# A change to a kernel

A Trainium2 kernel in raw Bass. Each change is traced through the code before it is run; then its result is given, and at the end why.

## The inputs

The reference program's inputs, by name, type and shape:

~~~text
L0_attn_a_x: float32 [4, 1024, 128]
L0_attn_a_Wk: float32 [128, 128]
L0_attn_a_Wq: float32 [128, 128]
L0_attn_a_Wv: float32 [128, 128]
L0_attn_a_Wo: float32 [128, 128]
L0_attn_a_bo: float32 [128]
L0_attn_a_kln_w: float32 [8]
L0_attn_a_kln_b: float32 [8]
L0_attn_a_qln_w: float32 [8]
L0_attn_a_qln_b: float32 [8]
L0_attn_b_ternary_factor_u: float32 [1024, 128]
L0_attn_b_ternary_factor_v: float32 [1024, 128]
L0_ffn_ln1_g: float32 [128]
L0_ffn_ln1_b: float32 [128]
L0_ffn_attn_w: float32 [128, 128]
L0_ffn_ln2_g: float32 [128]
L0_ffn_ln2_b: float32 [128]
L0_ffn_gate_w: float32 [8, 128]
L0_ffn_gate_proj: float32 [8, 512, 128]
L0_ffn_up_proj: float32 [8, 512, 128]
L0_ffn_down_proj: float32 [8, 128, 512]
~~~

## The kernel

This version passes the check below. Parts that the changes do not touch are left out, as marked.

~~~python
# ... lines 1 to 4 stand in the diff
F32R = mybir.dt.float32r
BF16 = mybir.dt.bfloat16
U32 = mybir.dt.uint32
I32 = mybir.dt.int32
ALU = mybir.AluOpType
ACT = mybir.ActivationFunctionType
AX = mybir.AxisListType
P = 128
BATCH, SEQ, DIM = 4, 1024, 128
TILES = SEQ // P
ALL = BATCH * TILES
HALF = 512
EPS = 1e-5
HEADS, HD = 16, 8
GROUP = 4
GROUPS = HEADS // GROUP
STACK = P // GROUP
# ... lines 22 to 24 left out
EXPERTS, INTER = 8, 512
BLOCKS = INTER // P
UNITS = EXPERTS * BLOCKS
GTOK = 4
TOP = 2
UNROLL = 8
HALVES = 2
HALF_NB = -(-(TOP * ALL // HALVES + EXPERTS - 1) // UNROLL) * UNROLL
NB = HALVES * HALF_NB
AHEAD = 6
# ... lines 35 to 39 left out
class Link:
    def __init__(self, eng, sem, base=0):
        self.eng, self.sem, self.base, self.n = eng, sem, base, 0
    def __call__(self, ins):
        self.n += 1
        ins.then_inc(self.sem, 1)
        self.eng.wait_ge(self.sem, self.base + self.n)
def row_moments(dve, link, stats, mean, spread, work, tiles, spread_twice=None):
# ... lines 48 to 50 left out
    link(dve.scalar_tensor_tensor(out=work, in0=work, scalar=0.25, in1=work, op0=ALU.mult, op1=ALU.mult))
    link(dve.tensor_tensor(spread, stats[:, 0:tiles, 2], stats[:, 0:tiles, 5], ALU.add))
    link(dve.scalar_tensor_tensor(out=spread, in0=spread, scalar=1.0 / DIM, in1=work, op0=ALU.mult, op1=ALU.add))
# ... lines 54 to 61 left out
def clear_semaphores(nc, sems):
    with nc.Block() as block:
        @block.gpsimd
        def _(pool):
            numbers = sorted(s.num for s in sems)
            while numbers:
# ... lines 68 to 70 left out
                pool.sem_clear(range(numbers[0], numbers[0] + n))
                del numbers[:n]
def setup_phase(nc, d, k):
    with ExitStack() as ctx, ExitStack() as phase:
        def sb(name, shape, dt=F32):
            return ctx.enter_context(nc.sbuf_tensor(name, shape, dt))
        sems = []
        def sem(name):
            sems.append(ctx.enter_context(nc.semaphore(name)))
            return sems[-1]
# ... lines 81 to 87 left out
        x_in, attn_in, small_in, vec_in, col_in = (
            sem(n) for n in ("x_in", "attn_in", "small_in", "vec_in", "col_in"))
        ident_zero, ident_done, consts_done, ones_done, ident16_done, vec_full, small_full, copied = (
            sem(n) for n in ("ident_zero", "ident_done", "consts_done", "ones_done", "ident16_done", "vec_full", "small_full", "copied"))
        below_ones, below_done, clear_zero, rows_counted, row_doubled = (
            sem(n) for n in ("below_ones", "below_done", "clear_zero", "rows_counted", "row_doubled"))
        centre, apart_zero, other_zero = (sem(n) for n in ("centre", "apart_zero", "other_zero"))
# ... lines 95 to 97 left out
        def _(sp):
# ... lines 99 to 108 left out
            sp.dma_start(small_raw[0:EXPERTS, 1, :], d["gate_w"]).then_inc(small_in, 16)
# ... lines 110 to 115 left out
        def _(act):
            act.wait_ge(small_full, 1)
            act.copy(k["attn_wT"][:, :], small_turned[:, 0:DIM])
            act.copy(k["gate_wT"][:, :], small_turned[:, DIM:DIM + EXPERTS]).then_inc(copied, 1)
        @block.gpsimd
        def _(pool):
# ... lines 122 to 139 left out
        def _(dve):
# ... lines 141 to 153 left out
            dve.tensor_reduce(head_sums[:, :], by_head, AX.X, ALU.add).then_inc(centre, 1)
# ... lines 155 to 159 left out
            dve.tensor_scalar(row_twice[:, :], row_numbers[:, 0:1], 2.0, None, ALU.mult).then_inc(row_doubled, 1)
# ... lines 161 to 166 left out
        def _(pe):
# ... lines 168 to 173 left out
            pe.transpose(small_turned[:, DIM:DIM + EXPERTS], small_raw[0:EXPERTS, 1, :],
                         k["ident"][0:EXPERTS, 0:EXPERTS]).then_inc(small_full, 1)
# ... lines 176 to 181 left out
def attention_phase(nc, d, k):
    RINGS = 6
    HALVES_OF = 2
    HALF_T = TILES // HALVES_OF
    SCORE_UNITS, MAX_UNITS = 38, 39
# ... lines 187 to 190 left out
    with ExitStack() as ctx, ExitStack() as phase:
        def sb(name, shape, dt=F32):
            return ctx.enter_context(nc.sbuf_tensor(name, shape, dt))
        sems = []
        def sem(name):
            sems.append(ctx.enter_context(nc.semaphore(name)))
            return sems[-1]
# ... lines 198 to 220 left out
        x_in, rows_clear, link_sem, var_ready, dev_ready, z_ready, stack_ready, shift_ready = (
            sem(n) for n in ("a_x_in", "a_rows_clear", "a_link", "a_var_ready", "a_dev_ready", "a_z_ready", "a_stack_ready", "a_shift_ready"))
        squares_ready, rstd_ready, scaled_done, affine_done, v_ready = (
            sem(n) for n in ("a_squares_ready", "a_rstd_ready", "a_scaled_done", "a_affine_done", "a_v_ready"))
        first_var, first_dev, rounded = sem("a_first_var"), sem("a_first_dev"), sem("a_rounded")
        unit_full, kept, weighed, o_free, k_spread = (sem(n) for n in ("a_unit_full", "a_kept", "a_weighed", "a_o_free", "a_k_spread"))
        unit_free = [sem(f"a_unit_free{i}") for i in range(RINGS)]
# ... lines 228 to 249 left out
        SCORES, MAXES = list(score_units()), list(max_units())
# ... lines 251 to 256 left out
        def sequence(g, prev, prep, follows):
            first_stack = 4 if g == GROUPS - 1 else 0
            begin, end, made = PLACE[first_stack + 4], 36, 0
            for i in range(SCORE_UNITS):
# ... lines 261 to 272 left out
                if follows and begin <= i <= end:
                    upto = -(-MAX_UNITS * (i - begin + 1) // (end - begin + 1))
# ... lines 275 to 340 left out
        def _(sp):
# ... lines 342 to 375 left out
        def _(pe):
# ... lines 377 to 397 left out
            def maxima_unit(u, G, g, n, stacks=()):
                qt, h, heads, k0, k1, masked, _ = MAXES[n]
# ... lines 400 to 511 left out
        def _(act):
# ... lines 513 to 603 left out
        def _(pool):
            def square(nb, a, heads=slice(0, HEADS)):
                one = qk[:, :, a, heads, :]
                pool.tensor_tensor(qk_sq[:, a, :, heads, :], one, one, ALU.mult).then_inc(squares_ready, 1)
            def affine(nb, a, heads=slice(0, HEADS)):
# ... lines 609 to 611 left out
                pool.tensor_tensor(one, one, qk_rstd[:, a, :, heads].unsqueeze(3).broadcast_to(rows), ALU.mult).then_inc(scaled_done, 1)
                for i in range(2):
                    w = k["ln_rows"][:, (2 * a + i) * HD:(2 * a + i + 1) * HD].unsqueeze(1).unsqueeze(1).broadcast_to(rows)
                    pool.wait_ge(scaled_done, 4 * nb + 2 * (1 - a) + i + 1)
                    pool.tensor_tensor(one, one, w, (ALU.mult, ALU.add)[i]).then_inc((scaled_done, affine_done)[i], 1)
# ... lines 617 to 629 left out
            def keep(u, G, j, made):
                u.wait_emptied(pool, made)
                pool.tensor_tensor(steps[:, j:j + 1], ones_column, ones_column, ALU.add)
                mine = prob[j % 2][:, :, j * P:(j + 1) * P]
# ... lines 634 to 678 left out
        def _(dve):
# ... lines 680 to 695 left out
            def square_sums(link, nb, heads=slice(0, HEADS)):
# ... lines 697 to 701 left out
                dve.tensor_scalar(var, var, 1.0 / HD, EPS, ALU.mult, ALU.add).then_inc(var_ready, 1)
            def head_rstd(nb, heads=slice(0, HEADS)):
                dve.wait_ge(dev_ready, 2 * nb + 2)
                dve.reciprocal(qk_rstd[:, :, :, heads], qk_dev[:, :, :, heads]).then_inc(rstd_ready, 1)
            def first_group(u, link):
# ... lines 707 to 718 left out
                dve.tensor_scalar(var, var, 1.0 / HD, EPS, ALU.mult, ALU.add).then_inc(first_var, 1)
# ... lines 720 to 742 left out
            def maxima_unit(u, n):
                qt, h, heads, k0, k1, _, part = MAXES[n]
# ... lines 745 to 748 left out
            def shift(u, link, g, n, made):
                u.wait_emptied(dve, made)
                mine, heads = slice(n * HALF_T, (n + 1) * HALF_T), slice(g * GROUP, (g + 1) * GROUP)
# ... lines 752 to 755 left out
                dve.scalar_tensor_tensor(out=lo.bitcast(F32R), in0=maxima[:, mine, :, 0], scalar=-1.0, in1=hi,
                                         op0=ALU.mult, op1=ALU.subtract).then_inc(shift_ready, 1)
            def normalise(u, link, g, n):
                src = u.next()
                u.wait_full(dve)
                mine = slice(n * HALF_T, (n + 1) * HALF_T)
                o = src[:, :].rearrange("p (t h s) -> p t h s", t=HALF_T, s=STACK)
                link(dve.reciprocal(o_den[:, mine, :], o[:, :, :, HD]))
                dve.tensor_tensor(o_tok[:, mine, g * GROUP:(g + 1) * GROUP, :], o[:, :, :, 0:HD],
                                  o_den[:, mine, :].unsqueeze(3).broadcast_to([P, HALF_T, GROUP, HD]), ALU.mult).then_inc(u.free(), 1)
            def add_out(u, link, b, n):
# ... lines 767 to 770 left out
                dve.tensor_tensor(proj[:, n * HALF_T:(n + 1) * HALF_T, :], o, bo, ALU.add).then_inc(u.free(), 1)
# ... lines 772 to 842 left out
def moe_phase(nc, d, k, name, first_time, out_dram=None):
    GROUPS_ALL = ALL // GTOK
    HALF_GROUPS = GROUPS_ALL // HALVES
    COLS = GTOK * DIM
    DOWNS = EXPERTS
    CHUNKS = 3 * EXPERTS
    RAWS = 12
    FACTOR_PARTS = CH * DIM // HALF
# ... lines 851 to 857 stand in the diff
            return ctx.enter_context(nc.sbuf_tensor(f"{name}_{n}", shape, dt))
        sems = []
        def sem(n):
            sems.append(ctx.enter_context(nc.semaphore(f"{name}_{n}")))
            return sems[-1]
        def pair(n):
            return [ctx.enter_context(nc.psum_tensor(f"{name}_{n}{i}", [P, HALF], F32)) for i in range(2)]
# ... lines 865 to 869 left out
        logits, pick, other, chosen = (sb(n, [P, ALL, EXPERTS]) for n in ("logits", "pick", "other", "chosen"))
        count0, count1, place = (sb(n, [P, HALF_TILES, EXPERTS]) for n in ("count0", "count1", "place"))
        rank = sb("rank", [P, EXPERTS])
        blocks_int = sb("blocks_int", [P, EXPERTS], U32)
        blocks, first0, first1 = (sb(n, [P, EXPERTS]) for n in ("blocks", "first0", "first1"))
        at_block = sb("at_block", [P, HALF_NB, EXPERTS])
# ... lines 876 to 878 left out
        best, second, first_at = (sb(n, [P, ALL]) for n in ("best", "second", "first_at"))
        ratio, share = k["ratio"], k["share"]
        raw = [k[n][:, i * HALF:(i + 1) * HALF] for n in ("uv", "uvT") for i in range(FACTOR_PARTS)]
        raw += [sb(f"raw{i}", [P, HALF])[:, :] for i in range(RAWS - len(raw))]
        w_hi, w_lo = ([sb(f"w_{part}{i}", [P, UNITS * P], F32R) for i in range(2)] for part in ("hi", "lo"))
        w_down = sb("w_down", [P, UNITS * DIM])
        t_rows = [sb(f"t_rows{i}", [P, ROW]) for i in range(UNROLL)]
        goes_to = [sb(f"goes_to{i}", [P, 1], U32) for i in range(UNROLL)]
        t32 = [sb(f"t32{i}", [P, P]) for i in range(2)]
        t_hi, t_lo = ([sb(f"{n}{i}", [P, P], F32R) for i in range(2)] for n in ("t_hi", "t_lo"))
        silu = [sb(f"silu{i}", [P, HALF]) for i in range(2)]
        inner = [sb(f"inner{i}", [P, HALF]) for i in range(2)]
        innerT = [sb(f"innerT{i}", [P, HALF]) for i in range(2)]
        y_rows = [sb(f"y_rows{i}", [P, DIM]) for i in range(RING)]
        sent_rows, back_rows = k["sent_rows", name], k["back_rows"]
        landing = [h[:, :], norm_all[:, :, :].rearrange("p t e -> p (t e)")]
        norm, normT = inner, silu
        gate, up, out = pair("gate"), pair("up"), pair("out")
# ... lines 897 to 902 stand in the diff
        link_sem, stats_done, var_ready, dev_ready, scale_ready = (
            sem(n) for n in ("link", "stats_done", "var_ready", "dev_ready", "scale_ready"))
        y_done, norm_ready, turn_full, normT_ready, product_full, product_free = (
            sem(n) for n in ("y_done", "norm_ready", "turn_full", "normT_ready", "product_full", "product_free"))
        norm_kept, gap_ready, ratio_ready = (sem(n) for n in ("norm_kept", "gap_ready", "ratio_ready"))
        chosen_ready, counts_full, places_ready, table_ready, x_summed = (
            sem(n) for n in ("chosen_ready", "counts_full", "places_ready", "table_ready", "x_summed"))
        sent, scattered = (k[n, name] for n in ("sent", "scattered"))
        sems.extend(sent)
        if not first_time:
            sems.extend(scattered)
        loaded = [sem(f"loaded{i}") for i in range(UNROLL)]
        t_turned, t32_ready, goes_ready, t_hi_ready, t_lo_ready, gate_full, up_full, inner_turned, y_full, y_ready = (
            sem(n) for n in ("t_turned", "t32_ready", "goes_ready", "t_hi_ready", "t_lo_ready", "gate_full", "up_full",
                             "inner_turned", "y_full", "y_ready"))
        silu_ready, inner_ready, innerT_ready = (
            [sem(f"{n}{i}") for i in range(2)] for n in ("silu_ready", "inner_ready", "innerT_ready"))
        landed = [sem(f"landed{g}") for g in range(GROUPS_ALL)]
        first_added, token_done = sem("first_added"), sem("token_done")
        out_stored = sem("out_stored")
        factors_in, factors_scaled, factors_turned = (sem(n) for n in ("factors_in", "factors_scaled", "factors_turned"))
# ... lines 924 to 931 left out
        def beside(a, turn_no, g):
# ... lines 933 to 940 left out
        def tiles(a):
            return slice(a * HALF_TILES, (a + 1) * HALF_TILES)
        def half(b):
            it, i = b
            return it * (UNROLL // 2) + i // 2
        def number(b):
            it, i = b
            return it * UNROLL + i
        def ring(b):
            it, i = b
            return it * (UNROLL // RING) + i // RING
        def earlier(b, n):
            it, i = b
            return (it, i - n)
        @block.sync
        def _(sp):
            for c in range(CHUNKS):
                e, mat, _ = chunk(c)
# ... lines 959 to 961 left out
                    ins = sp.dma_start(raw[c % RAWS][:, :], d["down_proj"][e])
                else:
                    ins = sp.dma_start(raw[c % RAWS][:, :].rearrange("p (n h) -> p n h", h=DIM),
                                       d[("gate_proj", "up_proj")[mat]][e].rearrange("(n p) h -> p n h", p=P))
                ins.then_inc(raw_in[c % RAWS], 16)
            def load(n, a, slot):
# ... lines 968 to 973 stand in the diff
            def bring_back(a):
                sp.wait_ge(x_summed, GROUPS_ALL)
                for s in scattered:
                    sp.wait_ge(s, 16 * (a + 1) * (HALF_NB // RING))
                rows = back_rows[a][0:TOP * HALF_TILES * P, :].rearrange("(t p n) e -> p t n e", p=P, n=TOP)
                for g in range(HALF_GROUPS):
                    sp.dma_start(landing[a][:, g * TOP * COLS:(g + 1) * TOP * COLS].rearrange("p (t n e) -> p t n e", n=TOP, e=DIM),
                                 rows[:, g * GTOK:(g + 1) * GTOK, :, :]).then_inc(landed[a * HALF_GROUPS + g], 16)
            sp.wait_ge(sent[0], 16 * SENT)
            for n in range(UNROLL):
                load(n, 0, n)
            steps = NB // UNROLL
            crossing = HALF_STEPS - 1
# ... lines 987 to 993 stand in the diff
                    sp.dma_start(factors[rows], d[src].rearrange("(c r) z -> r c z", r=RANK)).then_inc(factors_in, 16)
            body(crossing, [0 if i + AHEAD < UNROLL else 1 for i in range(UNROLL)])
            body(crossing + 1, [1] * UNROLL)
            bring_back(0)
            with sp.Fori(crossing + 2, steps - 1) as it:
                body(it, [1] * UNROLL)
            body(steps - 1, [1 if i + AHEAD < UNROLL else None for i in range(UNROLL)])
            sp.wait_ge(goes_ready, NB - UNROLL + 1)
            load(HALF_NB, 1, 0)
# ... lines 1003 to 1010 left out
            if out_dram is not None:
# ... lines 1012 to 1014 left out
                sp.wait_ge(out_stored, 16 * GROUPS_ALL)
        @block.tensor
        def _(pe):
# ... lines 1018 to 1026 left out
            def head(a, turn_no):
                w = k[("attn_wT", "gate_wT")[turn_no]]
                cols = w.shape[1]
# ... lines 1030 to 1041 left out
                mine = groups(a)
                turn_group(mine[0])
                for i, g in enumerate(mine):
# ... lines 1045 to 1054 left out
                    for c in beside(a, turn_no, i):
                        turn_weight(c)
            def count(a):
                pe.wait_ge(chosen_ready, a + 1)
                flat = chosen[:, tiles(a), :].rearrange("p t e -> p (t e)")
                pe.matmul(tally[a][:, 0:FLAT], k["below"][:, :], flat, start=True, stop=True)
                pe.matmul(tally[a][:, FLAT:2 * FLAT], k["ones"][:, :], flat, start=True, stop=True)
                pe.matmul(tally[a][:, 2 * FLAT:2 * FLAT + P], k["ones"][:, :], k["below"][:, :], start=True, stop=True).then_inc(counts_full, 1)
            head(0, 0)
            head(0, 1)
            for c in range(DOWNS // 2):
                turn_weight(c)
            count(0)
            for c in range(DOWNS // 2, DOWNS):
                turn_weight(c)
            head(1, 0)
            head(1, 1)
# ... lines 1072 to 1078 stand in the diff
            def products(to, w, e, i):
                cols = ds(e * INTER, INTER)
                pe.matmul(to[:, :], t_lo[i][:, :], w_hi[w][:, cols], start=True, stop=False)
                pe.matmul(to[:, :], t_hi[i][:, :], w_hi[w][:, cols], start=False, stop=False)
                return pe.matmul(to[:, :], t_hi[i][:, :], w_lo[w][:, cols], start=False, stop=True)
            def turn_inner(b, fresh):
                p = b[1] % 2
# ... lines 1086 to 1102 left out
            def body(it, first):
                experts = {i: expert((it, i)) for i in ((0,) if first else (-3, 0))}
                for i in range(UNROLL):
                    b, p, e = (it, i), i % 2, experts[i]
                    if not (first and i < 2):
                        turn_inner(earlier(b, 2), first and i < 4)
                    if not (first and i < 3):
                        down(earlier(b, 3), experts[i - 3], first and i < 4)
                    pe.wait_ge(t32_ready, number(b) + 1)
                    turn_rows((it, i + 1))
                    pe.wait_ge(t_lo_ready, number(b) + 1)
                    if not (first and i < 2):
                        pe.wait_ge(silu_ready[p], half(b))
                    products(gate[p], 0, e, p).then_inc(gate_full, 1)
                    if not (first and i < 2):
                        pe.wait_ge(inner_ready[p], half(b))
                    products(up[p], 1, e, p).then_inc(up_full, 1)
                    if not first and i < 2:
                        experts[i - 2] = expert((it, i - 2))
                    if i + 1 < UNROLL:
# ... lines 1123 to 1129 stand in the diff
                turn_inner(earlier(end, n), False)
                down(earlier(end, n + 1), expert(earlier(end, n + 1)), False)
            down(earlier(end, 1), expert(earlier(end, 1)), False)
            if first_time:
                pe.wait_ge(factors_scaled, 1)
                for i in range(FACTOR_PARTS):
                    for j in range(HALF // DIM):
                        at = i * HALF + j * DIM
# ... lines 1138 to 1140 left out
        def _(act):
# ... lines 1142 to 1153 left out
            def weight_high(c):
                _, mat, cols = chunk(c)
                act.wait_ge(weight_full, c + 1)
                if mat == 2:
                    act.copy(w_down[:, cols], out[c % 2][:, :]).then_inc(down_taken, 1)
                else:
                    act.copy(w_hi[mat][:, cols], out[c % 2][:, :]).then_inc(weight_hi, 1)
            def head(a, turn_no):
# ... lines 1162 to 1164 left out
                mine = groups(a)
# ... lines 1166 to 1182 left out
            act.wait_ge(gap_ready, 1)
            act.activation(ratio[:, :], second[:, :], ACT.Exp).then_inc(ratio_ready, 1)
# ... lines 1185 to 1195 left out
            def body(it, first):
                for i in range(UNROLL):
                    b, p = (it, i), i % 2
                    high_rows((it, i + 1), first and i < 1)
                    act.wait_ge(gate_full, number(b) + 1)
                    if not (first and i < 2):
                        act.wait_ge(inner_ready[p], half(b))
                    act.activation(silu[p][:, :], gate[p][:, :], ACT.Silu).then_inc(silu_ready[p], 1)
                    if not (first and i < 1):
                        copy_turned(earlier(b, 1), first and i < 3)
# ... lines 1206 to 1215 left out
        def _(pool):
            pool.wait_ge(scale_ready, 1)
            for g in range(GROUPS_ALL):
                for t in range(GTOK):
                    at = g * GTOK + t
                    ins = pool.tensor_scalar(h[:, at * DIM:(at + 1) * DIM], k["x"][:, at * DIM:(at + 1) * DIM], mean[:, at:at + 1],
                                             rstd[:, at:at + 1], ALU.subtract, ALU.mult)
                ins.then_inc(y_done, 1)
            def send(a, j):
                t, n = a * HALF_TILES + j // TOP, j % TOP
                pool.indirect_dma_start(sent_rows[a][:, :], bass.IndirectOffsetOnAxis(ap=row_of[:, n, t:t + 1], axis=0),
                                        norm_all[:, t, :], None).then_inc(sent[a], 16)
            def scatter(n):
                pool.wait_ge(y_ready, n + 1)
                pool.indirect_dma_start(back_rows[n // HALF_NB][:, :], bass.IndirectOffsetOnAxis(ap=goes_to[n % UNROLL][:, :], axis=0),
                                        y_rows[n % RING][:, :], None).then_inc(scattered[n % RING], 16)
# ... lines 1232 to 1248 stand in the diff
        def _(dve):
            link = Link(dve, link_sem)
            for e in range(EXPERTS):
                ins = dve.memset(rank[:, e:e + 1], float(EXPERTS - e))
            link(ins)
            dve.memset(code_of[:, NB:NB + 1], 0.0)
# ... lines 1255 to 1261 left out
            def weight_low(c):
                e, mat, cols = chunk(c)
                dve.wait_ge(weight_hi, c - DOWNS + 1)
                dve.tensor_tensor(w_lo[mat][:, cols], out[c % 2][:, :], w_hi[mat][:, cols].bitcast(F32), ALU.subtract).then_inc(weight_free, 1)
            def first_head(a):
                for i, g in enumerate(groups(a)):
# ... lines 1268 to 1270 left out
                    mine = h[:, g * COLS:(g + 1) * COLS]
                    dve.tensor_tensor(mine, mine, up[g % 2][:, :], ALU.add).then_inc(product_free, 1)
# ... lines 1273 to 1280 left out
                row_moments(dve, link, k["stats"][:, tiles(a), :], mean2[:, :], spread2[:, :], work2[:, :], HALF_TILES).then_inc(var_ready, 1)
# ... lines 1282 to 1284 left out
            def second_head(a):
                for i, g in enumerate(groups(a)):
                    for t in range(GTOK):
                        at, mine = g * GTOK + t, i * GTOK + t
                        ins = dve.tensor_scalar(norm_all[:, at, 0:DIM], h[:, at * DIM:(at + 1) * DIM], mean2[:, mine:mine + 1],
                                                rstd2[:, mine:mine + 1], ALU.subtract, ALU.mult)
                    ins.then_inc(norm_kept, 1)
                for i, g in enumerate(groups(a)):
                    dve.wait_ge(product_full, step_of(a, 1, g) + 1)
                    dve.tensor_copy(flat_logits[:, g * GTOK * EXPERTS:(g + 1) * GTOK * EXPERTS],
                                    up[g % 2][:, 0:GTOK * EXPERTS]).then_inc(product_free, 1)
                    for c in beside(a, 1, i):
                        weight_low(c)
                dve.wait_ge(product_free, step_of(a, 1, g) + 1)
            def over_experts(column):
                return column.unsqueeze(2).broadcast_to([P, HALF_TILES, EXPERTS])
            def pick_first(dst, values, top, at):
                link(dve.tensor_reduce(top, values, AX.X, ALU.max))
                link(dve.tensor_tensor(dst, values, over_experts(top), ALU.is_equal))
                ranks = rank[:, :].unsqueeze(1).broadcast_to([P, HALF_TILES, EXPERTS])
# ... lines 1305 to 1352 stand in the diff
            dve.wait_ge(dev_ready, 1)
            link(dve.reciprocal(rstd[:, :], dev[:, :]))
            dve.scalar_tensor_tensor(out=away[:, :], in0=mean[:, :], scalar=-1.0, in1=rstd[:, ALL:2 * ALL],
                                     op0=ALU.mult, op1=ALU.mult).then_inc(scale_ready, 1)
# ... lines 1357 to 1369 stand in the diff
                if not fresh:
                    dve.wait_ge(t_lo_ready, number(b) - 1)
                dve.tensor_scalar(t32[p][:, :], t_turn[:, 0:P], k["ln_cols"][:, 2:3], k["ln_cols"][:, 3:4],
                                  ALU.mult, ALU.add).then_inc(t32_ready, 1)
                dve.scalar_tensor_tensor(out=goes_to[slot][:, :], in0=t_rows[slot][:, DIM + 1:DIM + 2], scalar=code_of[:, ds(number(b), 1)],
                                         in1=t_rows[slot][:, DIM:DIM + 1], op0=ALU.not_equal, op1=ALU.add).then_inc(goes_ready, 1)
                dve.wait_ge(t_hi_ready, number(b) + 1)
                dve.tensor_tensor(t_lo[p][:, :], t32[p][:, :], t_hi[p][:, :].bitcast(F32), ALU.subtract).then_inc(t_lo_ready, 1)
            def result(b, fresh):
# ... lines 1379 to 1381 left out
                dve.tensor_copy(y_rows[b[1] % RING][:, :], y_ps[:, 0:DIM]).then_inc(y_ready, 1)
            def add_choice(a, at, t, n):
                xs = k["x"][:, ds(t * DIM, DIM)]
                if n:
                    dve.wait_ge(first_added, t + 1)
                dve.scalar_tensor_tensor(out=xs, in0=landing[a][:, ds((TOP * at + n) * DIM, DIM)], scalar=(share, ratio)[n][:, ds(t, 1)],
                                         in1=xs, op0=ALU.mult, op1=ALU.add).then_inc((first_added, token_done)[n], 1)
# ... lines 1389 to 1398 stand in the diff
                        dve.wait_ge(inner_turned, number(b) - 1)
# ... lines 1400 to 1405 stand in the diff
                            for g in groups(0):
                                dve.wait_ge(landed[g], 16)
                        add_choice(0, t, t, i % 2)
# ... lines 1409 to 1415 stand in the diff
                body(it, False, True)
            for n in (2, 1):
                result((NB // UNROLL, -n), False)
            if first_time:
                dve.wait_ge(factors_in, 32)
                dve.tensor_scalar(k["uv"][:, :], k["uv"][:, :], MSG_SCALE, None, ALU.mult).then_inc(factors_scaled, 1)
# ... lines 1422 to 1429 left out
def message_phase(nc, k):
    PAIRS = TILES // 2
    SIDE = TILES // 2
    MOVES = 16
    CHANNELS = BATCH * CH
    LATE = ALL // HALVES
    GROUPS_LATE = (ALL - LATE) // GTOK
    ADDING = {(0, 0): 0, (0, 1): 1, (0, CH - 1): 2, (1, 0): 3}
    with ExitStack() as ctx, ExitStack() as phase:
        def sb(n, shape, dt=F32):
            return ctx.enter_context(nc.sbuf_tensor(f"m_{n}", shape, dt))
        sems = []
        def sem(n):
            sems.append(ctx.enter_context(nc.semaphore(f"m_{n}")))
            return sems[-1]
        def ps(n, width):
            return ctx.enter_context(nc.psum_tensor(f"m_{n}", [P, width], F32))
# ... lines 1447 to 1466 left out
        link_sem, var_ready, dev_ready, z_ready, z_full, zT_high, zT_ready = (
            sem(n) for n in ("link", "var_ready", "dev_ready", "z_ready", "z_full", "zT_high", "zT_ready"))
        w_high, w_ready, uv_full, uv_taken, lo_ready, tok_full, tok_taken = (
            sem(n) for n in ("w_high", "w_ready", "uv_full", "uv_taken", "lo_ready", "tok_full", "tok_taken"))
        f_full, sig_ready, p2_done, turn_ready, p1_done = (
            sem(n) for n in ("f_full", "sig_ready", "p2_done", "turn_ready", "p1_done"))
        v2_taken, v1_taken, fin_w_ready, fin_full, msg_added, msg_full, x_added = (
            sem(n) for n in ("v2_taken", "v1_taken", "fin_w_ready", "fin_full", "msg_added", "msg_full", "x_added"))
        factors_swapped, v2_high, v1_high, fin_copied, fin_high = (
            sem(n) for n in ("factors_swapped", "v2_high", "v1_high", "fin_copied", "fin_high"))
        first_added, token_done = sem("first_added"), sem("token_done")
        landed = [sem(f"landed{i}") for i in range(2)]
        scattered = k["scattered", "f1"]
        sems.extend(scattered)
        swapped = [sem(f"swapped{i}") for i in range(2)]
        shuffled = [sem(f"shuffled{g}") for g in range(2)]
# ... lines 1483 to 1498 left out
        def first(n):
# ... lines 1500 to 1505 left out
        def _(sp):
            for to, of in ((slice(0, RANK), slice(RANK, P)), (slice(RANK, P), slice(0, RANK))):
                sp.dma_start(swapped_uv[to, :], k["uv"][of, :]).then_inc(factors_swapped, 16)
            def swap(m, p):
# ... lines 1510 to 1512 left out
                sp.dma_start(dst[RANK:P, :, HALF:SEQ].bitcast(F32), src[0:RANK, :, HALF:SEQ].bitcast(F32)).then_inc(swapped[p], 16)
# ... lines 1514 to 1522 left out
            for s in scattered:
                sp.wait_ge(s, 16 * HALVES * (HALF_NB // RING))
            for g in range(2):
                bring_back(g)
            def body(b, c, n, p):
                if b == 0 and at(c, CH - 2):
                    sp.wait_ge(token_done, 2 * GTOK)
                    for g in range(2, GROUPS_LATE):
                        bring_back(g)
                sp.wait_ge(turn_ready, 8 * n + 4)
                shuffle(n, 0, range(2))
                if not final(n):
                    swap(n + 1, 1 - p)
                shuffle(n, 0, range(2, 4))
                sp.wait_ge(turn_ready, 8 * n + 8)
                shuffle(n, 1, range(4))
            channels(sp, body)
        @block.tensor
        def _(pe):
# ... lines 1542 to 1549 left out
            def factors(m, p, b, c):
# ... lines 1551 to 1553 left out
                for i in range(2):
                    if not (isinstance(m, int) and m < 3):
                        pe.wait_ge(msg_added, 2 * (m - 3) + i + 1)
                    cols = slice(i * HALF, (i + 1) * HALF)
                    pe.matmul(unit[i][:, :], w_lo[p][:, :], zT_hi[:, cols], start=True, stop=False)
                    pe.matmul(unit[i][:, :], w_hi[p][:, :], zT_hi[:, cols], start=False, stop=False)
                    pe.matmul(unit[i][:, :], w_hi[p][:, :], zT_lo[:, cols], start=False, stop=True).then_inc(uv_full, 1)
# ... lines 1561 to 1566 left out
            def forces(n, j, p):
# ... lines 1568 to 1571 left out
                for lhs, rhs, start, stop in ((0, 1, True, False), (1, 1, False, False), (1, 0, False, True)):
                    for h in range(2):
                        cols = slice(h * HALF, (h + 1) * HALF)
# ... lines 1575 to 1624 left out
            def body(b, c, n, p):
                forces(n, 0, p)
                if not first(n):
                    onto_targets(n - 1, 3, 1 - p)
                    onto_sources(n - 1, 0, 1 - p)
                forces(n, 1, p)
                onto_targets(n, 0, p)
                if not final(n):
                    factors(n + 1, 1 - p, b + (1 if at(c, CH - 1) else 0), (c + 1) % CH if isinstance(c, int) else c + 1)
                forces(n, 2, p)
                onto_targets(n, 1, p)
                if not first(n):
                    onto_sources(n - 1, 1, 1 - p)
                if at(c, 1) and b:
                    turn_message(b - 1)
                    pe.wait_ge(x_added, 2 * b)
                if not final(n):
                    by_token(n + 1)
                forces(n, 3, p)
                onto_targets(n, 2, p)
                if not first(n):
                    if final(n):
                        message(n - 1, msg_added, 2 * (n - 2) + 1)
                    else:
                        message(n - 1, tok_taken, 2 * (n + 1) + 1)
                if at(c, CH - 2) and b + 1 < BATCH:
                    turn_z(b + 1)
# ... lines 1652 to 1658 left out
        def _(act):
            def deviation(i):
                mine = slice(i * LATE, (i + 1) * LATE)
                act.wait_ge(var_ready, i + 1)
                act.activation(dev[:, mine], spread[:, mine], ACT.Sqrt).then_inc(dev_ready, 1)
# ... lines 1664 to 1668 left out
            def empty_factors(m, p):
                if not first(m):
                    act.wait_ge(lo_ready, m)
                for i in range(2):
                    cols = slice(i * HALF, (i + 1) * HALF)
                    act.wait_ge(uv_full, 2 * m + i + 1)
                    act.copy(uv32[:, cols], unit[i][:, :])
                    act.copy(own_hi[p][:, cols], unit[i][:, :]).then_inc(uv_taken, 1)
# ... lines 1677 to 1692 left out
            def high_sources(n, g):
                act.wait_ge(p1_done, 2 * n + g + 1)
                cols = slice(g * 2 * P, (g + 1) * 2 * P)
                act.copy(v1T_hi[:, cols], v1_ps[:, cols]).then_inc(v1_high, 1)
# ... lines 1697 to 1699 left out
            def body(b, c, n, p):
                if b == 1 and at(c, CH - 2):
                    deviation(1)
                sigmoids(n, 0)
                if not first(n):
                    high_targets(n - 1)
                    high_sources(n - 1, 0)
                sigmoids(n, 1)
                if not final(n):
                    empty_factors(n + 1, 1 - p)
                sigmoids(n, 2)
                if not first(n):
                    high_sources(n - 1, 1)
                if not final(n):
                    empty_tokens(n + 1, 1 - p)
                sigmoids(n, 3)
                if at(c, CH - 2) and b + 1 < BATCH:
                    high_z(b + 1)
# ... lines 1718 to 1722 left out
        def _(pool):
            def low_factors(m, p):
                pool.wait_ge(uv_taken, 2 * m + 2)
                pool.tensor_tensor(own_lo[p][:, :], uv32[:, :], own_hi[p][:, :].bitcast(F32), ALU.subtract).then_inc(lo_ready, 1)
            def message_weights(n, c):
# ... lines 1728 to 1732 left out
                pool.tensor_tensor(fin_hi[:, :, :], fin_w[:, :, :], k["ones"][:, :].unsqueeze(1).broadcast_to([P, 2, DIM]), ALU.mult).then_inc(fin_high, 1)
# ... lines 1734 to 1737 left out
            def body(b, c, n, p):
                if not first(n):
                    message_weights(n - 1, (c - 1) % CH if isinstance(c, int) else c - 1)
                if not final(n):
                    low_factors(n + 1, 1 - p)
# ... lines 1743 to 1745 left out
        def _(dve):
            flat_stats = k["stats"][:, :, :].rearrange("p t s -> p (t s)")
            link = Link(dve, link_sem)
            def moments(i):
                mine = slice(i * LATE, (i + 1) * LATE)
                row_moments(dve, link, k["stats"][:, mine, :], mean[:, mine], spread[:, mine], work[:, mine], LATE).then_inc(var_ready, 1)
            def scale(i):
                mine = slice(i * LATE, (i + 1) * LATE)
                dve.wait_ge(dev_ready, i + 1)
                link(dve.reciprocal(rstd[:, mine], dev[:, mine]))
            def add_experts(g, i):
                dve.wait_ge(landed[g % 2], 16 * (g // 2 + 1))
                done = g * GTOK + 2 * i
# ... lines 1759 to 1764 left out
                        dve.scalar_tensor_tensor(out=xs, in0=landing[g % 2][:, 2 * i + t, n, :], scalar=k[("share", "ratio")[n]][:, token:token + 1],
                                                 in1=xs, op0=ALU.mult, op1=ALU.add).then_inc((first_added, token_done)[n], 1)
# ... lines 1767 to 1805 left out
            def empty_sources(n, g):
                dve.wait_ge(v1_high, 2 * n + g + 1)
                cols = slice(g * 2 * P, (g + 1) * 2 * P)
                dve.tensor_tensor(v1T_lo[:, cols], v1_ps[:, cols], v1T_hi[:, cols].bitcast(F32), ALU.subtract).then_inc(v1_taken, 1)
            def add_message(n, fresh):
                for i in range(2):
                    mine = msgT[:, :].rearrange("p (q s a) -> p s q a", q=4, a=STACK)[:, i * SIDE:(i + 1) * SIDE, :, :]
# ... lines 1813 to 1832 left out
            def body(b, c, n, p):
                turn(n, 0, 0)
                if not first(n):
                    empty_targets(n - 1)
                turn(n, 0, 1)
                late = ADDING.get((b, c)) if isinstance(c, int) else None
                if late is not None:
                    add_experts(late, 0)
                if not first(n):
                    empty_sources(n - 1, 0)
                for s in range(2):
                    turn(n, 1, s)
                if not (at(c, CH - 2) or at(c, CH - 1)) or b + 1 < BATCH:
                    weights(n + 2, (c + 2) % CH if isinstance(c, int) else c + 2, p)
                if at(c, CH - 2) and b + 1 < BATCH:
                    normalise(b + 1)
                for s in range(2):
                    turn(n, 2, s)
                if not first(n):
                    empty_sources(n - 1, 1)
                if at(c, 1) and b:
                    add_to_x(b - 1)
                if late is not None:
                    done = add_experts(late, 1)
                    if late == GROUPS_LATE - 1:
                        link(done)
                        moments(1)
                for s in range(2):
                    turn(n, 3, s)
                if not first(n):
                    add_message(n - 1, at(c, 1))
                if at(c, CH - 2) and b + 1 < BATCH:
                    low_z(b + 1)
# ... lines 1866 to 1873 left out
def hybrid_kernel(nc, d, out):
# ... lines 1875 to 1880 left out
    with ExitStack() as whole:
        for name in ("f1", "f2"):
            k["sent", name] = [whole.enter_context(nc.semaphore(f"{name}_sent{i}")) for i in range(HALVES)]
            k["scattered", name] = [whole.enter_context(nc.semaphore(f"{name}_scattered{i}")) for i in range(RING)]
# ... lines 1885 to 1925 left out
~~~

## The check

Each version is built for the chip and then run in the instruction-level simulator with its race detector on. The run must end, and the outputs must be finite and agree with the reference within bounds. A version can fail by a data race, a semaphore race, a deadlock, NaN or inf, wrong values, a read of memory that it has not written, or a refusal by the build. The simulator fills memory that was never written with NaN and refuses most reads of bytes that still belong to an earlier tile. The race detector takes semaphore waits and drains, with what follows from them, as order. Queue order serves between TensorE's matmuls and transposes, except in the row-tile case below; on another engine it does not order a compute instruction's write after an earlier compute instruction's read, whatever the distance. It also counts as data races, when nothing orders them, two engines on one PSUM bank and 32-partition quadrant, reads included; two matmuls from different row tiles of one tiling mode into one bank and quadrant; and two Pool instructions in which different Q7 cores both read or both write the same 16 partitions, the cores being counted from each operand's start partition. A wait on an engine's compute instruction covers its earlier compute instructions. Most reads of SBUF or PSUM bytes last written under another tensor's name are refused, padding included.

## Change 1, to the kernel above

~~~diff
--- before.py
+++ after.py
@@ -1,4 +1,5 @@
 from contextlib import ExitStack
+from itertools import islice
 import concourse.bass as bass
 from concourse import mybir
 F32 = mybir.dt.float32
@@ -851,7 +852,8 @@
     HALF_TILES = ALL // HALVES
     FLAT = HALF_TILES * EXPERTS
     SENT = TOP * HALF_TILES
-    LEAD = 6
+    SENDING = range(7, 32)
+    STEPS_BESIDE = 4
     HALF_STEPS = HALF_NB // UNROLL
     with ExitStack() as ctx, ExitStack() as phase:
         def sb(n, shape, dt=F32):
@@ -897,6 +899,8 @@
         inner_turn = out
         t_turn, y_ps = (ctx.enter_context(nc.psum_tensor(f"{name}_{n}", [P, HALF], F32)) for n in ("t_turn", "y_ps"))
         tally = [t_turn, y_ps]
+        counted = sb("counted", [P, 2 * FLAT + HALF_NB])
+        counts_kept = sem("counts_kept")
         raw_in = [sem(f"raw_in{i}") for i in range(RAWS)]
         weight_full, weight_hi, weight_free, down_taken = (
             sem(n) for n in ("weight_full", "weight_hi", "weight_free", "down_taken"))
@@ -968,6 +972,8 @@
                 sp.dma_start(t_rows[slot][:, :], sent_rows[a][ds((n - a * HALF_NB) * P, P), :]).then_inc(loaded[slot], 16)
             def body(it, fetches):
                 for i, fetched in enumerate(fetches):
+                    if fetched == 1 and i + AHEAD == UNROLL:
+                        sp.wait_ge(sent[1], 16 * SENT)
                     if fetched is not None:
                         sp.wait_ge(goes_ready, number((it, i + AHEAD - UNROLL)) + 1)
                         load(number((it, i + AHEAD)), fetched, (i + AHEAD) % UNROLL)
@@ -987,7 +993,6 @@
             body(0, [None if i + AHEAD < UNROLL else 0 for i in range(UNROLL)])
             with sp.Fori(1, crossing) as it:
                 body(it, [0] * UNROLL)
-            sp.wait_ge(sent[1], 16 * SENT)
             if first_time:
                 sp.wait_ge(weight_full, CHUNKS)
                 for rows, src in ((slice(0, RANK), "u"), (slice(RANK, P), "v")):
@@ -1072,7 +1077,8 @@
             count(1)
             pe.wait_ge(weight_free, CHUNKS - DOWNS)
             pe.wait_ge(down_taken, DOWNS)
-            pe.wait_ge(table_ready, HALVES)
+            pe.wait_ge(table_ready, 1)
+            pe.wait_ge(counts_kept, HALVES)
             def turn_rows(b):
                 pe.wait_ge(loaded[b[1] % UNROLL], 16 * (b[0] + b[1] // UNROLL + 1))
                 pe.transpose(t_turn[:, 0:P], t_rows[b[1] % UNROLL][:, 0:DIM], k["ident"][:, :]).then_inc(t_turned, 1)
@@ -1123,7 +1129,10 @@
                         experts[i + 1] = expert((it, i + 1))
             turn_rows((0, 0))
             body(0, True)
-            with pe.Fori(1, NB // UNROLL) as it:
+            with pe.Fori(1, HALF_STEPS) as it:
+                body(it, False)
+            pe.wait_ge(table_ready, HALVES)
+            with pe.Fori(HALF_STEPS, NB // UNROLL) as it:
                 body(it, False)
             end = (NB // UNROLL, 0)
             for n in (2, 1):
@@ -1232,17 +1241,18 @@
             pool.wait_ge(places_ready, 1)
             for j in range(SENT):
                 send(0, j)
-            pool.wait_ge(places_ready, HALVES)
-            for j in range(LEAD):
-                send(1, j)
             pool.wait_ge(product_free, step_of(1, 0, GROUPS_ALL - 1) + 1)
             for n in range(HALF_NB):
                 scatter(n)
-                if LEAD + n < SENT:
-                    send(1, LEAD + n)
-                if n % 4 == 3 and n // 4 < GROUPS_ALL:
-                    cols = slice(n // 4 * COLS, (n // 4 + 1) * COLS)
+                if n < GROUPS_ALL:
+                    cols = slice(n * COLS, (n + 1) * COLS)
                     pool.tensor_tensor(k["x"][:, cols], k["x"][:, cols], h[:, cols], ALU.add).then_inc(x_summed, 1)
+                if n in SENDING:
+                    if n == SENDING[0]:
+                        pool.wait_ge(places_ready, HALVES)
+                    done, upto = (SENT * i // len(SENDING) for i in (n - SENDING[0], n - SENDING[0] + 1))
+                    for j in range(done, upto):
+                        send(1, j)
             for n in range(HALF_NB, NB):
                 scatter(n)
         @block.vector
@@ -1305,48 +1315,75 @@
                 link(dve.tensor_tensor(dst, dst, ranks, ALU.mult))
                 link(dve.tensor_reduce(at, dst, AX.X, ALU.max))
                 link(dve.tensor_tensor(dst, dst, over_experts(at), ALU.is_equal))
-            def route(a):
+            def choose(a):
                 mine = tiles(a)
                 values, ours, others = logits[:, mine, :], pick[:, mine, :], other[:, mine, :]
                 pick_first(ours, values, best[:, mine], norm_all[:, mine, DIM + 1])
                 link(dve.scalar_tensor_tensor(out=values, in0=ours, scalar=MASKED, in1=values, op0=ALU.mult, op1=ALU.add))
                 pick_first(others, values, second[:, mine], first_at[:, mine])
                 dve.tensor_tensor(chosen[:, mine, :], ours, others, ALU.add).then_inc(chosen_ready, 1)
+            def keep_counts(a):
                 dve.wait_ge(counts_full, a + 1)
-                earlier_rows, tile_counts = (tally[a][:, i * FLAT:(i + 1) * FLAT].rearrange("p (t e) -> p t e", e=EXPERTS) for i in range(2))
+                dve.tensor_copy(counted[:, :], tally[a][:, 0:2 * FLAT + HALF_NB]).then_inc(counts_kept, 1)
+                dve.wait_ge(counts_kept, a + 1)
+            def place_rows(a):
+                mine = tiles(a)
+                ours, others = pick[:, mine, :], other[:, mine, :]
+                earlier_rows, tile_counts = (counted[:, i * FLAT:(i + 1) * FLAT].rearrange("p (t e) -> p t e", e=EXPERTS) for i in range(2))
                 src, dst = count0, count1
                 link(dve.tensor_copy(src[:, :, :], tile_counts))
+                yield
                 reach = 1
                 while reach < HALF_TILES:
                     dve.tensor_copy(dst[:, 0:reach, :], src[:, 0:reach, :])
                     link(dve.tensor_tensor(dst[:, reach:, :], src[:, reach:, :], src[:, 0:HALF_TILES - reach, :], ALU.add))
+                    yield
                     src, dst, reach = dst, src, 2 * reach
                 counts = src
                 link(dve.tensor_scalar(blocks_int[:, :], counts[:, HALF_TILES - 1, :], float(P - 1), None, ALU.add))
+                yield
                 link(dve.tensor_scalar(blocks_int[:, :], blocks_int[:, :], P.bit_length() - 1, None, ALU.logical_shift_right))
+                yield
                 link(dve.tensor_copy(blocks[:, :], blocks_int[:, :]))
+                yield
                 link(dve.tensor_copy(first0[:, :], blocks[:, :]))
+                yield
                 f_src, f_dst, reach = first0, first1, 1
                 while reach < EXPERTS:
                     dve.tensor_copy(f_dst[:, 0:reach], f_src[:, 0:reach])
                     link(dve.tensor_tensor(f_dst[:, reach:], f_src[:, reach:], f_src[:, 0:EXPERTS - reach], ALU.add))
+                    yield
                     f_src, f_dst, reach = f_dst, f_src, 2 * reach
                 firsts = f_dst
                 link(dve.tensor_tensor(firsts[:, :], f_src[:, :], blocks[:, :], ALU.subtract))
+                yield
                 link(dve.tensor_tensor(place[:, :, :], counts[:, :, :], tile_counts, ALU.subtract))
+                yield
                 link(dve.tensor_tensor(place[:, :, :], place[:, :, :], earlier_rows, ALU.add))
+                yield
                 link(dve.scalar_tensor_tensor(out=place[:, :, :], in0=firsts[:, :].unsqueeze(1).broadcast_to([P, HALF_TILES, EXPERTS]),
                                               scalar=float(P), in1=place[:, :, :], op0=ALU.mult, op1=ALU.add))
+                yield
                 for n, one in enumerate((ours, others)):
                     link(dve.tensor_tensor(dst[:, :, :], one, place[:, :, :], ALU.mult))
+                    yield
                     link(dve.tensor_reduce(row_of32[:, n, mine], dst[:, :, :], AX.X, ALU.add))
+                    yield
                 dve.tensor_copy(row_of[:, :, mine], row_of32[:, :, mine]).then_inc(places_ready, 1)
-                numbers = tally[a][:, 2 * FLAT:2 * FLAT + HALF_NB].unsqueeze(2).broadcast_to([P, HALF_NB, EXPERTS])
+                yield
+                numbers = counted[:, 2 * FLAT:2 * FLAT + HALF_NB].unsqueeze(2).broadcast_to([P, HALF_NB, EXPERTS])
                 nbs = slice(a * HALF_NB, (a + 1) * HALF_NB)
                 link(dve.tensor_tensor(at_block[:, :, :], numbers, firsts[:, :].unsqueeze(1).broadcast_to([P, HALF_NB, EXPERTS]), ALU.is_ge))
+                yield
                 link(dve.tensor_reduce(expert_sum[:, nbs], at_block[:, :, :], AX.X, ALU.add))
+                yield
                 dve.tensor_scalar(code_of[:, nbs], expert_sum[:, nbs], -1.0, float(EXPERTS + 1), ALU.mult, ALU.add)
                 dve.tensor_scalar(expert_of[:, nbs], expert_sum[0:1, nbs], -1.0, None, ALU.add).then_inc(table_ready, 1)
+            def shares():
+                dve.wait_ge(ratio_ready, 1)
+                link(dve.tensor_scalar(share[:, :], ratio[:, :], 1.0, None, ALU.add))
+                link(dve.reciprocal(share[:, :], share[:, :]))
+                link(dve.tensor_tensor(ratio[:, :], ratio[:, :], share[:, :], ALU.mult))
             for a in range(HALVES):
                 dve.tensor_copy(norm_all[:, tiles(a), DIM], k["sent_to"][:, :])
             row_moments(dve, link, k["stats"], mean[:, :], spread[:, 0:ALL], work[:, :], ALL, spread[:, ALL:2 * ALL]).then_inc(var_ready, 1)
@@ -1357,13 +1394,14 @@
             for a in range(HALVES):
                 first_head(a)
                 second_head(a)
-                route(a)
-            dve.tensor_tensor(second[:, :], second[:, :], best[:, :], ALU.subtract).then_inc(gap_ready, 1)
-            dve.wait_ge(table_ready, HALVES)
-            dve.wait_ge(ratio_ready, 1)
-            link(dve.tensor_scalar(share[:, :], ratio[:, :], 1.0, None, ALU.add))
-            link(dve.reciprocal(share[:, :], share[:, :]))
-            link(dve.tensor_tensor(ratio[:, :], ratio[:, :], share[:, :], ALU.mult))
+                choose(a)
+                if a:
+                    dve.tensor_tensor(second[:, :], second[:, :], best[:, :], ALU.subtract).then_inc(gap_ready, 1)
+                keep_counts(a)
+                if not a:
+                    for _ in place_rows(a):
+                        pass
+            dve.wait_ge(table_ready, 1)
             def rows_in(b, fresh):
                 p, slot = b[1] % 2, b[1] % UNROLL
                 dve.wait_ge(t_turned, number(b) + 1)
@@ -1389,10 +1427,12 @@
             def token_stats(t):
                 dve.wait_ge(token_done, t + 1)
                 stats_of(k["x"], t)
-            def body(it, first, adds=False):
+            def body(it, first, adds=False, beside=()):
                 for i in range(UNROLL):
                     b, p = (it, i), i % 2
                     rows_in((it, i + 1), first and i < 1)
+                    for _ in islice(beside, STEPS_BESIDE // 2):
+                        pass
                     dve.wait_ge(silu_ready[p], half(b) + 1)
                     dve.wait_ge(up_full, number(b) + 1)
                     if not (first and i < 2):
@@ -1400,6 +1440,8 @@
                     dve.tensor_tensor(inner[p][:, :], silu[p][:, :], up[p][:, :], ALU.mult).then_inc(inner_ready[p], 1)
                     if not (first and i < 2):
                         result(earlier(b, 2), first and i < RING + 2)
+                    for _ in islice(beside, STEPS_BESIDE - STEPS_BESIDE // 2):
+                        pass
                     if adds:
                         t = (it - HALF_STEPS - 1) * GTOK + i // 2
                         if i == 0:
@@ -1409,7 +1451,9 @@
                         if first_time and i % 2:
                             token_stats(t)
             rows_in((0, 0), True)
-            body(0, True)
+            body(0, True, beside=place_rows(1))
+            dve.wait_ge(table_ready, HALVES)
+            shares()
             with dve.Fori(1, HALF_STEPS + 1) as it:
                 body(it, False)
             with dve.Fori(HALF_STEPS + 1, NB // UNROLL) as it:
~~~

### Trace

1. The hunks in order.
 - Import: `islice`.
 - Constants: `LEAD` goes; `SENDING = range(7, 32)` and `STEPS_BESIDE = 4` come.
 - Allocation: SBUF `counted`, semaphore `counts_kept`.
 - SP: the wait on `sent[1]` moves from before the factor loads into `body`, at `i + AHEAD == UNROLL`.
 - PE: `table_ready` wait of 1 plus `counts_kept` wait of 2 before the blocks. The loop is split at `HALF_STEPS`, with `table_ready` 2 between the parts.
 - Pool: second-half sends move behind `scatter(7)` to `scatter(31)`; the `x` sums move to n = 0..7.
 - DVE: `route` becomes `choose`, `keep_counts`, generator `place_rows`, and `shares`. `place_rows(1)` is interleaved in `body(0)`.

2. Sizes. ALL = 32, HALF_TILES = 16, FLAT = 128, SENT = 32. HALF_NB = ceil(39/8)*8 = 40, NB = 80, HALF_STEPS = 5, crossing = 4, steps = 10. `counted` is 256 + 40 = 296 fp32 columns, 1184 bytes per partition. Growth is small and the total cannot be formed from the printed lines.

3. Is every copied column written? `count(a)` writes columns 0:128, 128:256 and 256:384 of `tally[a]`, and the last matmul increments `counts_full`. The copy reads 0:296 after `dve.wait_ge(counts_full, a + 1)`. It is one PSUM input into SBUF on VectorE, fp32 to fp32, which is legal. All bytes of `counted` are written before the first read, and `dve.wait_ge(counts_kept, a + 1)` orders that read.

4. `counted` is single. Can the copy for a = 1 overwrite it under reads of a = 0? The readers are `tensor_copy(src, tile_counts)`, the subtraction with `tile_counts`, the addition with `earlier_rows`, and the `at_block` comparison. Each stands inside `link(...)`, so each has completed before `place_rows(0)` ends. No write after a pending read.

5. PSUM reuse by PE. `tally` is `[t_turn, y_ps]`. `turn_rows((0, 0))` writes `t_turn`, and the first `down` writes `y_ps`. Formerly `table_ready` 2 covered DVE's reads. Now `pe.wait_ge(counts_kept, HALVES)` needs both copies done, and DVE reads `tally` nowhere else in the printed code. That wait also covers earlier DVE instructions, so the reads of `up` in `first_head(1)` and `second_head(1)` and the writes of `choose(1)` are ordered too. Closed by the `counts_kept` wait.

6. Does the generator finish in `body(0)`? Yields for a = 1: first copy 1; reach 1, 2, 4, 8 gives 4 (total 5); two `blocks_int` 7; `blocks` 8; `first0` 9; reach 1, 2, 4 gives 12; `firsts` 13; three `place` steps 16; four for the two choices 20; `row_of` 21; `at_block` 22; `expert_sum` 23; a 24th call runs the two last writes. Each block takes 2 + 2 calls, since `islice(beside, 2)` draws exactly two. After i = 0, 4 calls; after i = 3, 16; at i = 5, calls 21 to 24. Blocks 6 and 7 find it exhausted. `places_ready` and `table_ready` both reach 2 at i = 5.

7. Does an interleaved step break a dependent pair? No `yield` stands between `dve.tensor_copy(dst[:, 0:reach, :], ...)` and its following `link`, and that link's wait covers the copy. The scratch (`count0`, `count1`, `place`, `blocks`, `first0`, `at_block`) is its own storage; `norm, normT = inner, silu` aliases none of it. Reuse from a = 0 follows linked reads. The unlinked last instructions of a = 0 read `expert_sum[0:40]` and `row_of32` tiles 0..15, while a = 1 writes columns 40:80 and tiles 16..31. `Link` counts in Python, and all its calls are outside `Fori`, so the wait values match. The parameter `beside` hides the function only inside DVE's `body`, which never calls that function.

8. Can PE read a table entry too early? `body(0)` and `Fori(1, 5)` request experts up to number (4, 7) = 39; `experts[i + 1]` is guarded by `i + 1 < UNROLL`. `turn_rows((4, 8))` needs only `loaded`. Number 40 is asked for in `body(5)`, after `pe.wait_ge(table_ready, HALVES)`. DVE meanwhile writes `expert_of` 40:80 beside PE's reads of 0:40, which are disjoint bytes. On DVE, `rows_in` of 0..8 reads `code_of` of half 0 after `table_ready` 1; number 40 comes in `body(4)`, after the wait of 2. The body of `expert` is left out.

9. Pool order and possible deadlock. `scatter(7)` needs `y_ready` 8. Result 7 is in DVE `body(1)`, i = 1, after `body(0)` made `places_ready` 2, so the wait at n = 7 is met. DVE's `body(0)` needs at most the early scatters, which no longer stand behind `places_ready` 2. The old placement of that wait in front of `scatter(0)` is gone.

10. Send coverage. `SENT * i // 25` goes 0, 1, 2, 3, 5 and so on to 32 at i = 25. At n = 7, j = 0; at n = 31, i = 24 gives 30 up to 32. All 32 are sent once, and `sent[1]` ends at 512.

11. SP. `body(4, [0, 0, 1, ...])`: at i = 2 it waits `sent[1]` ≥ 512, then loads number 40 from `sent_rows[1]`. Can this hang? The last sends follow `scatter(31)`, hence result 31, hence DVE block 33, which first takes `rows_in(34)`. Loads through 39 were issued at (4, 1), waiting `goes_ready` ≥ 32 and not `sent[1]`. Blocks can advance past 33, so the sends come out. Later bodies repeat a satisfied wait; body 9 has `None` at i = 2. No cycle.

12. The factor loads no longer follow the `sent[1]` wait. They write memory that `raw` views, guarded by `sp.wait_ge(weight_full, CHUNKS)`; the sends read `norm_all` and `row_of`. No link between them. The overwriting of `norm_all` by `bring_back(1)` comes after the half-1 loads in SP's program, behind the wait of 512, which the Trainium skill's DMA page makes a full landing.

13. The moved `x` sums. Pool reads `h` and writes `x` at n = 0..7. The last writer of `h` is `first_head(1)`, covered by the `product_free` wait and again by `y_ready`. `second_head(1)` only reads `h`. `bring_back(0)`, which overwrites `h`, waits `x_summed` 8 and all the scatters of half 0. DVE adds into `x` only after `landed`. Pool's own early reads of `x` finished before the products that wait covers. Closed.

14. `gap_ready`. `second - best` follows linked writes of `best` and `second`, whose readers in `pick_first` are linked too. ACT computes `ratio`, and `shares()` waits `ratio_ready`. `share` and `ratio` are first read by `add_choice` in the later loop, after three linked steps. ACT's lines between `ratio_ready` and `body` are left out; the printed ACT body does not wait on the shares.

15. Builder limits: one more semaphore and a second PE `Fori` body. Register use by the left-out `expert` cannot be counted here. No printed line shows an illegal operand.

16. Weighing. The riskiest new access is PE's overwrite of `t_turn` and `y_ps` while half 1 is still being placed; `pe.wait_ge(counts_kept, HALVES)` closes it, with all placing done from the SBUF copy. Next is the late `sent[1]` wait, which closes because loads through 39 carry the blocks past 33. No fault remains in the printed lines, so the forecast is a pass, with some doubt for space and registers.

Verdict before the run: it passes the check (chance of passing: 88 in 100).

### Result

The version passed the check. It also gave the right result on a Trainium2 chip.

## Why change 1 passed

A near version failed with a data race:

~~~text
PsumBankConflict: PSUM bank conflict (core 0): DVE READ(f1_y_ps) and the earlier PE WRITE(f1_y_ps) both use PSUM bank 7, partitions 0-31, and nothing orders them: the earlier instruction is PE instruction #3740 and engine DVE is only synchronized with PE instructions through #3726.
Prior Instruction I-10604 :  PE Matmult out=[dt.float32@f1_y_ps_set:[[512, 128], [1, 128]]] in=[dt.float32@f1_w_down_set:R[PE_tmp_10602][[4096, 128], [1, 128]], dt.float32@f1_innerT1_set+384:[[512, 128], [1, 128]]] start_tensor_calc=False stop_tensor_calc=True tile_size=(128, 128) tile_position=(0, 0)  update:S[f1_y_full]++1
[cut]
~~~

From that version to this one:

~~~diff
--- before.py
+++ after.py
@@ -899,5 +899,7 @@
         inner_turn = out
         t_turn, y_ps = (ctx.enter_context(nc.psum_tensor(f"{name}_{n}", [P, HALF], F32)) for n in ("t_turn", "y_ps"))
-        tally = [t_turn[:, :], y_ps[:, P:HALF]]
+        tally = [t_turn, y_ps]
+        counted = sb("counted", [P, 2 * FLAT + HALF_NB])
+        counts_kept = sem("counts_kept")
         raw_in = [sem(f"raw_in{i}") for i in range(RAWS)]
         weight_full, weight_hi, weight_free, down_taken = (
@@ -1077,4 +1079,5 @@
             pe.wait_ge(down_taken, DOWNS)
             pe.wait_ge(table_ready, 1)
+            pe.wait_ge(counts_kept, HALVES)
             def turn_rows(b):
                 pe.wait_ge(loaded[b[1] % UNROLL], 16 * (b[0] + b[1] // UNROLL + 1))
@@ -1320,9 +1323,12 @@
                 pick_first(others, values, second[:, mine], first_at[:, mine])
                 dve.tensor_tensor(chosen[:, mine, :], ours, others, ALU.add).then_inc(chosen_ready, 1)
+            def keep_counts(a):
+                dve.wait_ge(counts_full, a + 1)
+                dve.tensor_copy(counted[:, :], tally[a][:, 0:2 * FLAT + HALF_NB]).then_inc(counts_kept, 1)
+                dve.wait_ge(counts_kept, a + 1)
             def place_rows(a):
                 mine = tiles(a)
                 ours, others = pick[:, mine, :], other[:, mine, :]
-                dve.wait_ge(counts_full, a + 1)
-                earlier_rows, tile_counts = (tally[a][:, i * FLAT:(i + 1) * FLAT].rearrange("p (t e) -> p t e", e=EXPERTS) for i in range(2))
+                earlier_rows, tile_counts = (counted[:, i * FLAT:(i + 1) * FLAT].rearrange("p (t e) -> p t e", e=EXPERTS) for i in range(2))
                 src, dst = count0, count1
                 link(dve.tensor_copy(src[:, :, :], tile_counts))
@@ -1366,5 +1372,5 @@
                 dve.tensor_copy(row_of[:, :, mine], row_of32[:, :, mine]).then_inc(places_ready, 1)
                 yield
-                numbers = tally[a][:, 2 * FLAT:2 * FLAT + HALF_NB].unsqueeze(2).broadcast_to([P, HALF_NB, EXPERTS])
+                numbers = counted[:, 2 * FLAT:2 * FLAT + HALF_NB].unsqueeze(2).broadcast_to([P, HALF_NB, EXPERTS])
                 nbs = slice(a * HALF_NB, (a + 1) * HALF_NB)
                 link(dve.tensor_tensor(at_block[:, :, :], numbers, firsts[:, :].unsqueeze(1).broadcast_to([P, HALF_NB, EXPERTS]), ALU.is_ge))
@@ -1390,8 +1396,10 @@
                 second_head(a)
                 choose(a)
+                if a:
+                    dve.tensor_tensor(second[:, :], second[:, :], best[:, :], ALU.subtract).then_inc(gap_ready, 1)
+                keep_counts(a)
                 if not a:
                     for _ in place_rows(a):
                         pass
-            dve.tensor_tensor(second[:, :], second[:, :], best[:, :], ALU.subtract).then_inc(gap_ready, 1)
             dve.wait_ge(table_ready, 1)
             def rows_in(b, fresh):
~~~

The easiest place to break was `y_ps`, the second entry of `tally`. Half 1 is placed inside DVE's `body(0, True, beside=place_rows(1))`, while PE already runs `down` into `y_ps`. `keep_counts` copies 296 columns to `counted` before the blocks, and `pe.wait_ge(counts_kept, HALVES)` holds PE's first row turn until both copies are done. Placement then reads only SBUF.

The near version had `y_ps[:, P:HALF]` as `tally[1]`, and `place_rows(1)` read it through `tile_counts`, `earlier_rows` and `numbers`. The columns are apart from those of `y_ps[:, 0:DIM]`, but the bank is the same. The message gives a DVE read of `f1_y_ps` and a PE matmul to its columns 0 to 127, bank 7, partitions 0-31, with PE instruction #3740 against synchronisation through #3726. The message does not print the DVE instruction, but `result`, the other printed DVE reader of `y_ps` in the blocks, is the same in the version that passed, so the read is one of the placement reads.

The rule is in the message and in the Trainium skill's page on PSUM: two engines may not use one bank and 32-partition quadrant at once, disjoint columns included. The full version also ran right on a chip; the near version on a chip is not run.

The trace in hindsight. The forecast was right. Step 5 decided it: after the `counts_kept` wait no DVE read of `tally` remains, so PE may reuse both banks. Recounted: 23 yields, hence 24 calls at 4 a block, ending in block 5; sends run from `scatter(7)` to `scatter(31)` and make 32; `sent[1]` reaches 512; loads through 39 need `goes_ready` no higher than 32. Steps 8, 12, 13 and 14 rest partly on left-out lines: `expert`, the call of `bring_back(1)`, `step_of`, and ACT's lines before its blocks. The result settles the doubts of steps 2 and 15 over space, semaphores and registers.

To carry over. When work that reads a PSUM tile is moved beside matmuls, check every remaining read by bank and 32-partition quadrant, not by column; an SBUF copy helps only if a wait of TensorE covers that copy (on it or on later work that follows it) before it reuses the bank.
